# A change to a kernel

A Trainium2 kernel in Tile for eight cores. Each change is traced through the code before it is run; then its result is given, and at the end why.

## The inputs

From the reference program:

~~~python
kernel_name = 'mk_seq_preln_d1_jaxref_r8_ee266e'
~~~

The reference program's inputs, by name, type and shape, before any split over the cores:

~~~text
L0_attn_x: bfloat16 [16, 256, 256]
L0_attn_w_q_down: bfloat16 [192, 256]
L0_attn_q_norm_w: bfloat16 [192]
L0_attn_w_q_nope: bfloat16 [2048, 192]
L0_attn_w_q_rope: bfloat16 [1024, 192]
L0_attn_w_kv_down: bfloat16 [64, 256]
L0_attn_kv_norm_w: bfloat16 [64]
L0_attn_w_k_nope: bfloat16 [2048, 64]
L0_attn_w_v_up: bfloat16 [2048, 64]
L0_attn_w_k_rope: bfloat16 [64, 256]
L0_attn_w_o: bfloat16 [256, 2048]
L0_ffn_up_kernel: bfloat16 [256, 1024]
L0_ffn_up_bias: bfloat16 [1024]
L0_ffn_down_kernel: bfloat16 [1024, 256]
L0_ffn_down_bias: bfloat16 [256]
~~~

## The kernel

This version passes the check below.

~~~python
from contextlib import ExitStack
import numpy as np
import ml_dtypes
import concourse.bass as bass
import concourse.tile as tile
from concourse import mybir
from concourse.kernels.custom_comms.mesh import tile_mesh_allgather_device
ALL = ("core_a", "core_b", "hbm")
GROUPS = [list(range(8))]
F32 = mybir.dt.float32
BF = mybir.dt.bfloat16
I32 = mybir.dt.int32
U16 = mybir.dt.uint16
AF = mybir.ActivationFunctionType
OP = mybir.AluOpType
AX = mybir.AxisListType
SHIFT = 55.0
SCALE = 192.0 ** -0.5
def input_shard_spec():
    return {
        "L0_attn_x": (ALL, None, None),
        "L0_attn_w_v_up": (ALL, None),
        "L0_attn_w_o": (None, ALL),
        "L0_ffn_up_kernel": (None, ALL),
        "L0_ffn_down_kernel": (ALL, None),
    }
def _tables():
    inv = 1.0 / 10000.0 ** (np.arange(0, 64, 2, dtype=np.float32) / 64.0)
    fr = np.arange(256, dtype=np.float32)[:, None] * inv[None, :]
    cos, sin = np.cos(fr), np.sin(fr)
    q = np.stack([np.tile(cos.T, (4, 1)), np.tile(sin.T, (4, 1))], axis=1)
    k = np.stack([cos.reshape(2, 128, 32), sin.reshape(2, 128, 32)], axis=0)
    k = k.transpose(2, 1, 0, 3)
    k = np.ascontiguousarray(k).astype(np.float32).reshape(128, 128)
    first = np.concatenate([np.eye(128).astype(ml_dtypes.bfloat16).view(np.float32), k], axis=1)
    return np.ascontiguousarray(first), q.astype(ml_dtypes.bfloat16)
def kernel(tc, ins, outs):
    nc = tc.nc
    out = outs[0]
    x = ins["L0_attn_x"]
    cst_np, qtab_np = _tables()
    cst_d = nc.inline_tensor(cst_np, name="cst")
    qtab_d = nc.inline_tensor(qtab_np, name="qtab")
    with (
        tc.sbuf_pool(name="const", bufs=1) as cp,
        tc.sbuf_pool(name="work", bufs=2) as wk,
        ExitStack() as stack,
    ):
        early = ExitStack()
        banks = {}
        for name in ("o", "m0", "m1"):
            banks[name] = stack.enter_context(tc.psum_pool(name=f"ps_{name}", bufs=1))
        for name in ("s0", "s1", "s2", "s3"):
            banks[name] = early.enter_context(tc.psum_pool(name=f"ps_{name}", bufs=1))
        def C(shape, dt, name):
            return cp.tile(shape, dt, name=name)
        def bank(i, shape, dt, name):
            return banks[i].tile(shape, dt, name=name, tag="p")
        turn = [0]
        held = [None]
        def psm(shape, dt, name):
            turn[0] ^= 1
            return bank(held[0] or ("m1", "m0")[turn[0]], shape, dt, name)
        def pso(shape, dt, name):
            return bank("o", shape, dt, name)
        cst = C([128, 192], F32, "cst")
        ident = cst[:, 0:64].bitcast(BF)
        ktab = cst[:, 64:192].rearrange("p (t c d) -> p t c d", t=2, c=2)
        x_sb = C([128, 4, 256], BF, "x_sb")
        natq = C([96, 2, 256], BF, "natq")
        natk = C([128, 256], BF, "natk")
        wqp = C([128, 3104], BF, "wq")
        wq = wqp[:, 0:3072].rearrange("p (h e q) -> p h e q", h=8, e=2)
        wk_ = C([128, 8, 2, 64], BF, "wk_")
        wr = C([128, 8, 192], BF, "wr")
        qtab = C([128, 2, 256], BF, "qtab_sb")
        nw = C([128, 256], BF, "nw")
        upb = C([8, 128], BF, "upb")
        upw = C([128, 2, 128], BF, "upw")
        dnw = C([128, 256], BF, "dnw")
        wv = C([128, 2, 64], BF, "wv")
        wo = C([128, 2, 256], BF, "wo")
        dbias = C([128, 256], BF, "dbias")
        def row(name, n):
            return ins[name][:].rearrange("(a b) -> a b", a=1).broadcast_to([128, n])
        xr = x[:, :, :].rearrange("b (s p) h -> p (b s) h", p=128)
        nc.sync.dma_start(out=x_sb[:, 0:2, :], in_=xr[:, 0:2, :])
        nc.scalar.dma_start(out=cst[:], in_=cst_d[:, :])
        nc.sync.dma_start(out=natq[:], in_=ins["L0_attn_w_q_down"][:, :].rearrange("(a p) h -> p a h", p=96))
        nc.sync.dma_start(out=natk[0:64, :], in_=ins["L0_attn_w_kv_down"][:, :])
        nc.sync.dma_start(out=natk[64:128, :], in_=ins["L0_attn_w_k_rope"][:, :])
        nc.sync.dma_start(out=wr[:], in_=ins["L0_attn_w_q_rope"][:, :].rearrange("(r j) q -> r j q", j=8))
        nc.sync.dma_start(out=x_sb[:, 2:4, :], in_=xr[:, 2:4, :])
        nc.sync.dma_start(out=wq, in_=ins["L0_attn_w_q_nope"][:, :].rearrange("(h p e) q -> p h e q", p=128, e=2))
        nc.sync.dma_start(out=wk_[:], in_=ins["L0_attn_w_k_nope"][:, :].rearrange("(h p e) q -> p h e q", p=128, e=2))
        nc.gpsimd.dma_start(out=nw[:, 0:192], in_=row("L0_attn_q_norm_w", 192))
        nc.gpsimd.dma_start(out=nw[:, 192:256], in_=row("L0_attn_kv_norm_w", 64))
        nc.gpsimd.dma_start(out=dnw[:], in_=ins["L0_ffn_down_kernel"][:, :])
        nc.gpsimd.dma_start(out=upw[:], in_=ins["L0_ffn_up_kernel"][:, :].rearrange("(k p) f -> p k f", p=128))
        nc.sync.dma_start(out=qtab[:], in_=qtab_d[:, :, :])
        nc.sync.dma_start(out=wo[:], in_=ins["L0_attn_w_o"][:, :].rearrange("(k p) v -> p k v", p=128))
        nc.sync.dma_start(out=wv[:], in_=ins["L0_attn_w_v_up"][:, :].rearrange("(h v) l -> v h l", v=128))
        nc.sync.dma_start(out=upb[:], in_=ins["L0_ffn_up_bias"][:].rearrange("(a b) -> a b", a=8))
        nc.sync.dma_start(out=dbias[:], in_=row("L0_ffn_down_bias", 256))
        nshift = C([128, 1], F32, "nshift")
        eps5 = C([128, 1], F32, "eps5")
        eps6 = C([128, 1], F32, "eps6")
        nhalf = C([128, 4], F32, "nhalf")
        kt_tok = C([128, 4, 129], BF, "kt_tok")
        st = C([128, 4, 6], F32, "st")
        mv = C([128, 4, 2], F32, "mv")
        rs1 = C([128, 4], F32, "rs1")
        xn = C([128, 4, 256], BF, "xn")
        xnT = C([128, 2, 512], BF, "xnT")
        cqT = C([96, 2, 512], BF, "cqT")
        Kp = C([128, 512], BF, "Kp")
        ss = C([128, 4, 2], F32, "ss")
        rr = C([128, 4, 2], F32, "rr")
        wT = C([128, 2, 320], BF, "wT")
        junk = C([128, 256], BF, "junk")
        R = C([96, 2, 2, 16, 4, 8], BF, "R")
        M = C([96, 2, 1024], BF, "M")
        vcol = C([128, 8], F32, "vcol")
        pack = C([128, 768], BF, "pack")
        pall = C([128, 8, 768], BF, "pall")
        Qps, abs_, t1s, t3s = [], [], [], []
        for b in range(2):
            Qps.append(C([128, 4, 4, 256], BF, f"Qp{b}"))
            abs_.append(C([128, 2, 4, 256], BF, f"ab{b}"))
            t1s.append(C([128, 4, 256], BF, f"t1{b}"))
            t3s.append(C([128, 4, 256], BF, f"t3{b}"))
        def rsqrt_cols(dst, src, n, eps):
            nc.gpsimd.tensor_scalar(dst, src, eps, None, op0=OP.add)
            nc.gpsimd.tensor_tensor(dst, dst, nhalf[:, 0:n], op=OP.pow)
        def rsqrt_act(dst, src, n, eps):
            lt = wk.tile([128, n], F32, name="lt")
            nc.scalar.activation(lt[:], src, AF.Ln, bias=(eps5 if eps == 1e-5 else eps6)[:], scale=1.0)
            nc.scalar.activation(dst, lt[:], AF.Exp, scale=-0.5)
        def ln1_stats(b, parts=(0, 1)):
            for i in parts:
                t = 2 * b + i
                nc.vector.bn_stats(st[:, t, :], x_sb[:, t, :])
                nc.vector.bn_aggr(mv[:, t, :], st[:, t, :])
        def ln1_apply(b):
            rsqrt_act(rs1[:, 2 * b:2 * b + 2], mv[:, 2 * b:2 * b + 2, 1], 2, 1e-5)
            for t in (2 * b, 2 * b + 1):
                nc.vector.tensor_scalar(xn[:, t, :], x_sb[:, t, :], mv[:, t, 0:1], rs1[:, t:t + 1], op0=OP.subtract, op1=OP.mult)
        def down_weights():
            for kk in range(2):
                p = bank(("s0", "s1")[kk], [128, 320], BF, "wTp")
                cs = slice(kk * 128, kk * 128 + 128)
                for a in range(2):
                    nc.tensor.transpose(p[:, a * 96:a * 96 + 96], natq[:, a, cs], ident[0:96, 0:96])
                nc.tensor.transpose(p[:, 192:320], natk[:, cs], ident)
                nc.scalar.copy(wT[:, kk, :], p[:])
        def x_transposed(b):
            p = bank("m0", [128, 2, 256], BF, "xnTp")
            for i in range(2):
                for kk in range(2):
                    nc.tensor.transpose(p[:, kk, i * 128:i * 128 + 128], xn[:, 2 * b + i, kk * 128:kk * 128 + 128], ident)
            nc.vector.tensor_copy(xnT[:, :, b * 256:b * 256 + 256], p[:])
        def proj_mm(b, bk):
            pr = pso([128, 2, 512], F32, "pr")
            prs = [pr[:, i, 0:256] for i in range(2)]
            pk = bank(bk, [128, 2, 64], F32, "prk")
            for i in range(2):
                t = 2 * b + i
                for kk in range(2):
                    nc.tensor.matmul(prs[i], lhsT=xnT[:, kk, t * 128:t * 128 + 128], rhs=wT[:, kk, 0:256], start=(kk == 0), stop=(kk == 1))
            for i in range(2):
                t = 2 * b + i
                for kk in range(2):
                    nc.tensor.matmul(pk[:, i, :], lhsT=xnT[:, kk, t * 128:t * 128 + 128], rhs=wT[:, kk, 256:320], start=(kk == 0), stop=(kk == 1))
            return prs, pk
        def proj_norm(b, prs):
            for i in range(2):
                t = 2 * b + i
                nc.scalar.activation(junk[:, 0:192], prs[i][:, 0:192], AF.Square, scale=192.0 ** -0.5, accum_out=ss[:, t, 0:1])
                nc.scalar.activation(junk[:, 192:256], prs[i][:, 192:256], AF.Square, scale=0.125, accum_out=ss[:, t, 1:2])
            s2 = ss[:, 2 * b:2 * b + 2, :].rearrange("p t c -> p (t c)")
            r2 = rr[:, 2 * b:2 * b + 2, :].rearrange("p t c -> p (t c)")
            rsqrt_act(r2, s2, 4, 1e-6)
        def rope_k(b, pk):
            m1 = wk.tile([128, 2, 2, 32], F32, name="m1")
            m2 = wk.tile([128, 2, 2, 32], F32, name="m2")
            for i in range(2):
                prk = pk[:, i, :].rearrange("p (a d) -> p a d", a=2)
                cosb = ktab[:, i, 0:1, :].broadcast_to([128, 2, 32])
                sinb = ktab[:, i, 1:2, :].broadcast_to([128, 2, 32])
                nc.vector.tensor_tensor(m1[:, i], prk, cosb, op=OP.mult)
                nc.vector.tensor_tensor(m2[:, i], prk, sinb, op=OP.mult)
            kk_ = kt_tok[:, 2 * b:2 * b + 2, :]
            nc.gpsimd.tensor_tensor(kk_[:, :, 0:32], m1[:, :, 0, :], m2[:, :, 1, :], op=OP.subtract)
            nc.gpsimd.tensor_tensor(kk_[:, :, 32:64], m1[:, :, 1, :], m2[:, :, 0, :], op=OP.add)
        cqs = [C([128, 192], BF, f"cq{t}") for t in range(4)]
        def latents_q(b, prs):
            for i in range(2):
                nc.vector.scalar_tensor_tensor(cqs[2 * b + i][:], prs[i][:, 0:192], rr[:, 2 * b + i, 0:1], nw[:, 0:192], op0=OP.mult, op1=OP.mult)
        def latents_qT(b, p2):
            for i in range(2):
                for c in range(2):
                    nc.tensor.transpose(p2[:, c, i * 128:i * 128 + 128], cqs[2 * b + i][:, c * 96:c * 96 + 96], ident)
            nc.vector.tensor_copy(cqT[:, :, b * 256:b * 256 + 256], p2[:])
        def latents_kv(b, prs):
            for i in range(2):
                t = 2 * b + i
                nc.vector.scalar_tensor_tensor(kt_tok[:, t, 64:128], prs[i][:, 192:256], rr[:, t, 1:2], nw[:, 192:256], op0=OP.mult, op1=OP.mult)
        def keys(b, p3):
            for i in range(2):
                nc.tensor.transpose(p3[:, i * 128:i * 128 + 128], kt_tok[:, 2 * b + i, 0:128], ident)
            nc.scalar.copy(Kp[:, b * 256:b * 256 + 256], p3[:])
        def rope_weights_mm(c, bk):
            pb = bank(bk, [96, 8, 128], BF, "pb")
            for j in range(8):
                nc.tensor.transpose(pb[:, j, :], wr[:, j, c * 96:c * 96 + 96], ident)
            return pb
        def rope_weights_out(c, a, pb, copy):
            sv = pb[:].rearrange("p j (h a d) -> p a h d j", h=16, a=2)
            copy(R[:, c, a], sv[:, a])
        def absorbed_weights(c, bk):
            pa = bk()
            for J in range(8):
                for e in range(2):
                    for h2 in range(2):
                        ps = slice(64 * h2, 64 * h2 + 64)
                        o = J * 384 + e * 192 + c * 96
                        nc.tensor.matmul(pa[h2][:, J * 64:J * 64 + 64], lhsT=wqp[ps, o:o + 128], rhs=wk_[ps, J, e, :], start=(e == 0), stop=(e == 1))
            Mv = M[:, c, :].rearrange("p (j h l) -> p j h l", j=8, h=2)
            for h2 in range(2):
                nc.scalar.copy(Mv[:, :, h2, :], pa[h2][0:96, :].rearrange("p (j l) -> p j l", j=8))
        def rope_mm(b, g, dst):
            bs = slice(b * 256, b * 256 + 256)
            for a in range(2):
                for c in range(2):
                    l = R[:, c, a, 4 * g:4 * g + 4].rearrange("p h d j -> p (h d j)")
                    nc.tensor.matmul(dst[:, a, :], lhsT=l, rhs=cqT[:, c, bs], start=(c == 0), stop=(c == 1))
            return dst
        def rope_out(b, g, dst):
            nc.scalar.copy(abs_[b][:, :, g, :], dst)
        def rope_rot(b, g2, eng=None):
            gs = slice(2 * g2, 2 * g2 + 2)
            A, B = abs_[b][:, 0, gs, :], abs_[b][:, 1, gs, :]
            t1, t3 = t1s[b], t3s[b]
            cosb = qtab[:, 0:1, :].broadcast_to([128, 2, 256])
            sinb = qtab[:, 1:2, :].broadcast_to([128, 2, 256])
            t2 = wk.tile([128, 2, 256], BF, name="t2")
            t4 = wk.tile([128, 2, 256], BF, name="t4")
            Q = Qps[b]
            first = False
            eng = eng or nc.vector
            def place(a, e, ta, tb, op):
                for h4 in range(4):
                    ps = slice(32 * h4, 32 * h4 + 32)
                    dst = Q[32 * a:32 * a + 32, h4, gs, :]
                    if first:
                        (nc.gpsimd if h4 == 3 else nc.vector).tensor_tensor(dst, ta[ps, gs], tb[ps], op=op)
                    else:
                        if h4 == 0:
                            e.tensor_tensor(ta[:, gs], ta[:, gs], tb[:], op=op)
                        (nc.gpsimd if h4 % 2 else nc.sync).dma_start(out=dst, in_=ta[ps, gs])
            nc.vector.tensor_tensor(t1[:, gs], A, cosb, op=OP.mult)
            nc.vector.tensor_tensor(t2[:], B, sinb, op=OP.mult)
            if first:
                place(0, nc.vector, t1, t2, OP.subtract)
            eng.tensor_tensor(t3[:, gs], B, cosb, op=OP.mult)
            eng.tensor_tensor(t4[:], A, sinb, op=OP.mult)
            if not first:
                place(0, nc.vector, t1, t2, OP.subtract)
            place(1, eng, t3, t4, OP.add)
        def latent_mm(b, jj, dst):
            bs = slice(b * 256, b * 256 + 256)
            for j in range(2):
                J = jj * 2 + j
                for c in range(2):
                    nc.tensor.matmul(dst[:, j, :], lhsT=M[:, c, J * 128:J * 128 + 128], rhs=cqT[:, c, bs], start=(c == 0), stop=(c == 1))
            return dst
        def latent_out(b, jj, dst, copy):
            Q2 = Qps[b][:, :, jj, :].rearrange("p (j e) q -> p e j q", e=2)
            for e in range(2):
                copy(Q2[64:128, e], dst[64 * e:64 * e + 64])
        def latent_pair_out(b, p, dst, copy):
            Q2 = Qps[b][:, :, 2 * p:2 * p + 2, :].rearrange("p (j e) g q -> p e g j q", e=2)
            for e in range(2):
                copy(Q2[64:128, e], dst[64 * e:64 * e + 64])
        wt_ = C([128, 16, 32], BF, "wt_")
        wa = C([128, 16, 32], BF, "wa")
        qa = C([128, 16, 32], BF, "qa")
        hi = C([128, 512], BF, "hi")
        lo = C([128, 512], BF, "lo")
        lo2 = C([128, 512], BF, "lo2")
        g4 = C([128, 16, 32], BF, "g4")
        g5 = C([128, 4, 128], BF, "g5")
        sclb = C([128, 16], BF, "sclb")
        iscb = C([128, 16], BF, "iscb")
        g5f = g5[:].rearrange("p a b -> p (a b)").bitcast(U16)
        wtf = wt_[:].rearrange("p a b -> p (a b)").bitcast(U16)
        def quant_a():
            pq = bank("s0", [128, 4, 128], BF, "pq")
            for kk in range(2):
                nc.tensor.transpose(pq[:, 2 + kk, :], dnw[:, kk * 128:kk * 128 + 128], ident)
            for kk in range(2):
                nc.tensor.transpose(pq[:, kk, :], upw[:, kk, :], ident)
            nc.vector.tensor_copy(wt_[:].rearrange("p a b -> p (a b)"), pq[:].rearrange("p a b -> p (a b)"))
        def quant_b():
            nc.vector.tensor_scalar(wa[:].rearrange("p a b -> p (a b)").bitcast(U16), wtf, 0x7FFF, None, op0=OP.bitwise_and)
            amax = C([128, 16], F32, "amax")
            nc.vector.tensor_reduce(amax[:], wa[:], axis=AX.X, op=OP.max)
            nc.vector.tensor_scalar(amax[:], amax[:], 1e-30, None, op0=OP.max)
            p2e = C([128, 16], F32, "p2e")
            nc.vector.tensor_scalar(p2e[:].bitcast(I32), amax[:].bitcast(I32), 0x7F800000, None, op0=OP.bitwise_and)
            nc.vector.tensor_scalar(sclb[:], p2e[:], 0.25, None, op0=OP.mult)
            isc = C([128, 16], F32, "isc")
            nc.vector.reciprocal(isc[:], sclb[:])
            nc.vector.tensor_copy(iscb[:], isc[:])
            nc.gpsimd.tensor_tensor(qa[:], wa[:], iscb[:].unsqueeze(2).broadcast_to([128, 16, 32]), op=OP.mult)
        def quant_c():
            qf = qa[:].rearrange("p a b -> p (a b)")
            nc.vector.tensor_scalar(lo[:], qf, 0.25, 0.5, op0=OP.is_ge, op1=OP.mult)
            nc.vector.tensor_scalar(lo2[:], qf, 0.75, 0.5, op0=OP.is_ge, op1=OP.mult)
            nc.vector.tensor_scalar(hi[:], qf, 1.0, None, op0=OP.max)
            nc.vector.tensor_scalar(hi[:].bitcast(U16), hi[:].bitcast(U16), 0x20, None, op0=OP.add)
            nc.vector.tensor_scalar(hi[:].bitcast(U16), hi[:].bitcast(U16), 0xFFC0, None, op0=OP.bitwise_and)
            nc.vector.tensor_scalar(hi[:], hi[:], 6.0, -1.0, op0=OP.min, op1=OP.add)
            nc.vector.tensor_scalar(g5f, wtf, 0x8000, None, op0=OP.bitwise_and)
            nc.gpsimd.tensor_tensor(lo[:], lo[:], lo2[:], op=OP.add)
            nc.gpsimd.tensor_tensor(hi[:], hi[:], lo[:], op=OP.add)
            nc.gpsimd.tensor_tensor(g4[:], hi[:].rearrange("p (a b) -> p a b", a=16), sclb[:].unsqueeze(2).broadcast_to([128, 16, 32]), op=OP.mult)
        def quant_d(pz):
            nc.vector.tensor_tensor(g5f, g5f, g4[:].rearrange("p a b -> p (a b)").bitcast(U16), op=OP.bitwise_or)
            for kk in range(4):
                nc.tensor.transpose(pz[:, kk, :], g5[:, kk, :], ident)
            nc.vector.tensor_copy(pack[:, 0:512], pz[:].rearrange("p a b -> p (a b)"))
        woT = C([128, 2, 256], BF, "woT")
        def value_weights_a(pw):
            for h in range(2):
                for kk in range(2):
                    nc.tensor.transpose(pw[:, h, kk * 128:kk * 128 + 128], wo[:, kk, h * 128:h * 128 + 128], ident)
            nc.vector.tensor_copy(woT[:], pw[:])
        def value_weights_b(pn):
            nc.tensor.matmul(pn[0:64, :], lhsT=wv[:, 0, :], rhs=woT[:, 0, :], start=True, stop=True)
            nc.tensor.matmul(pn[64:128, :], lhsT=wv[:, 1, :], rhs=woT[:, 1, :], start=True, stop=True)
            nc.scalar.copy(pack[:, 512:768], pn[:])
        def up_bias(vps):
            nc.tensor.transpose(vps[:], upb[:], ident[0:8, 0:8])
            nc.vector.tensor_copy(vcol[:], vps[:])
        warm = C([128, 512], BF, "warm")
        def keep_warm(n):
            pwm = bank("m1", [128, 512], F32, "pwm")
            for _ in range(n):
                nc.tensor.matmul(pwm[:], lhsT=warm[:, 0:128], rhs=warm[:], start=True, stop=True)
        ET = mybir.EngineType
        stack.enter_context(tc.manual_schedule(engines={ET.PE, ET.Activation, ET.DVE, ET.Pool}))
        nc.scalar.preload_act_table_set("natural_log_exp_and_others")
        nc.vector.memset(warm[:], 0.0)
        nc.vector.memset(eps5[:], 1e-5)
        nc.vector.memset(eps6[:], 1e-6)
        nc.vector.memset(nshift[:], -SHIFT)
        nc.vector.memset(wqp[:, 3072:3104], 0.0)
        nc.gpsimd.memset(nhalf[:], -0.5)
        nc.gpsimd.memset(kt_tok[:, :, 128:129], 1.0)
        V = nc.vector.tensor_copy
        A = nc.scalar.copy
        HB = [128, 2, 256]
        keep_warm(5)
        ln1_stats(0)
        ln1_apply(0)
        down_weights()
        keep_warm(1)
        x_transposed(0)
        ln1_stats(1, (0,))
        pb0 = rope_weights_mm(0, "s2")
        prs0, pk0 = proj_mm(0, "s3")
        for a in range(2):
            rope_weights_out(0, a, pb0, V)
        ln1_stats(1, (1,))
        quant_a()
        pb1 = rope_weights_mm(1, "s1")
        proj_norm(0, prs0)
        for a in range(2):
            rope_weights_out(1, a, pb1, A)
        keep_warm(2)
        latents_q(0, prs0)
        latents_qT(0, bank("m0", [96, 2, 256], BF, "p2"))
        latents_kv(0, prs0)
        rope_k(0, pk0)
        ln1_apply(1)
        r0 = rope_mm(0, 0, bank("s2", HB, F32, "pr2")[:])
        r1 = rope_mm(0, 1, bank("m1", HB, F32, "pr2")[:])
        rope_out(0, 0, r0)
        rope_out(0, 1, r1)
        def m_pair():
            t = pso([128, 2, 512], F32, "pa")
            return [t[:, 0], t[:, 1]]
        absorbed_weights(0, m_pair)
        x_transposed(1)
        rope_rot(0, 0)
        absorbed_weights(1, lambda: [bank(n, [128, 512], F32, "pa")[:] for n in ("s0", "s3")])
        keys(0, bank("s1", [128, 256], BF, "p3"))
        r2 = rope_mm(0, 2, bank("s2", HB, F32, "pr2")[:])
        r3 = rope_mm(0, 3, bank("m1", HB, F32, "pr2")[:])
        rope_out(0, 2, r2)
        rope_out(0, 3, r3)
        prs1, pk1 = proj_mm(1, "m0")
        proj_norm(1, prs1)
        rope_rot(0, 1)
        l0 = latent_mm(0, 0, bank("s0", HB, F32, "pl")[:])
        l1 = latent_mm(0, 1, bank("s3", HB, F32, "pl")[:])
        latent_out(0, 0, l0, A)
        latent_out(0, 1, l1, A)
        latents_q(1, prs1)
        latents_kv(1, prs1)
        rope_k(1, pk1)
        early.close()
        ps_s = stack.enter_context(tc.psum_pool(name="ps_s", bufs=2, reuse_waits="tile"))
        rl = C([128, 2, 4, 2, 4], F32, "rl")
        x2 = C([128, 4, 256], F32, "x2")
        xn2 = C([128, 4, 256], BF, "xn2")
        xn2T = C([128, 2, 512], BF, "xn2T")
        y = C([128, 4, 256], BF, "y")
        OT0 = C([128, 8, 256], BF, "OT0")
        OT1 = C([128, 8, 256], BF, "OT1")
        OTs = (OT0, OT1)
        Ps = {}
        Ons = {}
        def S(k, kt):
            b, g2, hp = k // 4, k % 4 // 2, k % 2
            if kt == 0:
                Ps[k] = wk.tile([128, 2, 2, 2, 256], BF, name="P", bufs=4)
            sc = ps_s.tile([128, 2, 512], F32, name="sc", tag="s")
            for i in range(2):
                nc.tensor.matmul(
                    sc[:, i, :], lhsT=Kp[:, b * 256 + kt * 128:b * 256 + kt * 128 + 128],
                    rhs=Qps[b][:, 2 * hp + i, 2 * g2:2 * g2 + 2, :].rearrange("p g q -> p (g q)"),
                    start=True, stop=True,
                )
            nc.scalar.activation(Ps[k][:, kt].rearrange("p h g q -> p (h g q)"), sc[:].rearrange("p h q -> p (h q)"), AF.Exp, bias=nshift[:], scale=SCALE)
        def AV(k):
            b, P = k // 4, Ps[k]
            Ons[k] = wk.tile([128, 2, 4, 64], BF, name="On", bufs=3)
            o = pso([128, 2, 512], F32, "o")
            ov = o[:, :, 0:260].rearrange("p t (h l) -> p t h l", h=4)
            for qt in range(2):
                for gi in range(2):
                    for hi_ in range(2):
                        for kt in range(2):
                            nc.tensor.matmul(
                                ov[:, qt, 2 * gi + hi_, :], lhsT=P[:, kt, hi_, gi, qt * 128:qt * 128 + 128],
                                rhs=kt_tok[:, 2 * b + kt, 64:129], start=(kt == 0), stop=(kt == 1),
                            )
            r = rl[:, b, k % 4, :, :]
            nc.vector.reciprocal(r, ov[:, :, :, 64])
            nc.vector.tensor_tensor(Ons[k][:], ov[:, :, :, 0:64], r.unsqueeze(3).broadcast_to([128, 2, 4, 64]), op=OP.mult)
        def T(k):
            b, g2, hp = k // 4, k % 4 // 2, k % 2
            pt = psm([128, 2, 2, 128], BF, "pt")
            for gi in range(2):
                for qt in range(2):
                    nc.tensor.transpose(pt[:, gi, qt, :], Ons[k][:, qt, 2 * gi:2 * gi + 2, :].rearrange("p h l -> p (h l)"), ident)
            OTv = OTs[b][:].rearrange("p (g h) q -> p g h q", h=2)
            nc.vector.tensor_copy(OTv[:, 2 * g2:2 * g2 + 2, hp, :], pt[:].rearrange("p j a q -> p j (a q)"))
        st2 = C([128, 4, 6], F32, "st2")
        mv2 = C([128, 4, 2], F32, "mv2")
        rs2 = C([128, 4], F32, "rs2")
        def oproj_mm(po, b, qt, J, first, last):
            nc.tensor.matmul(po, lhsT=OTs[b][:, J, qt * 128:qt * 128 + 128], rhs=pall[:, J, 512:768], start=first, stop=last)
        def oproj_group(po, k):
            g2, hp = k % 4 // 2, k % 2
            for qt in range(2):
                for gi in range(2):
                    oproj_mm(po[:, qt, :], 1, qt, 4 * g2 + 2 * gi + hp, k == 4 and gi == 0 and qt == 0, k == 7 and gi == 1 and qt == 1)
        def ln2_a(b, po, rsqrt):
            T = slice(2 * b, 2 * b + 2)
            nc.vector.tensor_tensor(x2[:, T, :], po[:], x_sb[:, T, :], op=OP.add)
            for t in (2 * b, 2 * b + 1):
                nc.vector.bn_stats(st2[:, t, :], x2[:, t, :])
            for t in (2 * b, 2 * b + 1):
                nc.vector.bn_aggr(mv2[:, t, :], st2[:, t, :])
            rsqrt(rs2[:, T], mv2[:, T, 1], 2, 1e-5)
            for t in (2 * b, 2 * b + 1):
                nc.vector.tensor_scalar(xn2[:, t, :], x2[:, t, :], mv2[:, t, 0:1], rs2[:, t:t + 1], op0=OP.subtract, op1=OP.mult)
            for t in (2 * b, 2 * b + 1):
                nc.gpsimd.tensor_tensor(x2[:, t, :], x2[:, t, :], dbias[:], op=OP.add)
        def ln2_b(b):
            p = psm([128, 2, 256], BF, "xnTp2")
            for qt in range(2):
                t = 2 * b + qt
                for kk in range(2):
                    nc.tensor.transpose(p[:, kk, qt * 128:qt * 128 + 128], xn2[:, t, kk * 128:kk * 128 + 128], ident)
            nc.vector.tensor_copy(xn2T[:, :, b * 256:b * 256 + 256], p[:])
        hTs = [C([128, 8, 256], BF, f"hT{b}") for b in range(2)]
        def up(b, f2, alloc):
            bs = slice(b * 256, b * 256 + 256)
            pu = alloc(HB, F32, "pu")
            for i in range(2):
                f = 2 * f2 + i
                for kk in range(2):
                    nc.tensor.matmul(pu[:, i, :], lhsT=pall[:, f, kk * 128:kk * 128 + 128], rhs=xn2T[:, kk, bs], start=(kk == 0), stop=(kk == 1))
            return pu
        def gelu(b, f2, pu):
            for i in range(2):
                f = 2 * f2 + i
                nc.scalar.activation(hTs[b][:, f, :], pu[:, i, :], AF.Gelu_apprx_tanh, bias=vcol[:, f:f + 1], scale=1.0)
        def down(b, pd, f2):
            for f in (2 * f2, 2 * f2 + 1):
                for qt in range(2):
                    nc.tensor.matmul(pd[:, qt, 0:256], lhsT=hTs[b][:, f, qt * 128:qt * 128 + 128], rhs=pall[:, f, 256:512], start=(f == 0), stop=(f == 7))
        def finish(b, pd):
            for qt in range(2):
                t = 2 * b + qt
                nc.vector.tensor_tensor(y[:, t, :], pd[:, qt, 0:256], x2[:, t, :], op=OP.add)
        S(0, 0)
        l2 = latent_mm(0, 2, bank("m1", HB, F32, "pl")[:])
        latents_qT(1, pso([96, 2, 256], BF, "p2"))
        quant_b()
        latent_out(0, 2, l2, A)
        S(0, 1)
        l3 = latent_mm(0, 3, bank("m0", HB, F32, "pl")[:])
        r01 = pso([128, 2, 2, 256], F32, "pr2")
        for i in range(2):
            rope_mm(1, i, r01[:, i])
        nc.scalar.copy(abs_[1][:, :, 0:2, :].rearrange("p a g q -> p g a q"), r01[:])
        latent_out(0, 3, l3, A)
        S(1, 0)
        rope_rot(1, 0)
        r2 = rope_mm(1, 2, bank("m1", HB, F32, "pr2")[:])
        r3 = rope_mm(1, 3, bank("m0", HB, F32, "pr2")[:])
        rope_out(1, 2, r2)
        rope_out(1, 3, r3)
        S(1, 1)
        quant_c()
        rope_rot(1, 1, nc.gpsimd)
        l01 = pso([128, 2, 2, 256], F32, "pl")
        for i in range(2):
            latent_mm(1, i, l01[:, i])
        latent_pair_out(1, 0, l01, A)
        keys(1, bank("m1", [128, 256], BF, "p3"))
        S(2, 0)
        quant_d(bank("m0", [128, 4, 128], BF, "pz"))
        value_weights_a(bank("m1", [128, 2, 256], BF, "pw"))
        S(2, 1)
        AV(0)
        value_weights_b(bank("m0", [128, 256], F32, "pn"))
        tile_mesh_allgather_device(tc, pall[:], pack[:], "R p f -> S p R f", replica_groups=GROUPS)
        l2 = latent_mm(1, 2, bank("m1", HB, F32, "pl")[:])
        S(3, 0)
        latent_out(1, 2, l2, A)
        T(0)
        AV(1)
        S(3, 1)
        l3 = latent_mm(1, 3, psm(HB, F32, "pl")[:])
        latent_out(1, 3, l3, A)
        AV(2)
        T(1)
        S(4, 0)
        T(2)
        S(4, 1)
        AV(3)
        up_bias(psm([128, 8], BF, "vps"))
        S(5, 0)
        T(3)
        S(5, 1)
        AV(4)
        S(6, 0)
        T(4)
        S(6, 1)
        AV(5)
        po0 = psm(HB, F32, "po")
        for qt in range(2):
            for J in range(8):
                oproj_mm(po0[:, qt, :], 0, qt, J, J == 0, J == 7)
        ln2_a(0, po0, rsqrt_act)
        S(7, 0)
        T(5)
        ln2_b(0)
        po1 = bank("m0", HB, F32, "po")
        held[0] = "m1"
        oproj_group(po1, 4)
        S(7, 1)
        AV(6)
        oproj_group(po1, 5)
        T(6)
        oproj_group(po1, 6)
        def s2(shape, dt, name):
            return ps_s.tile([128, 2, 512], dt, name=name, tag="s")[:, 0, :].rearrange("p (i q) -> p i q", i=2)
        us = [up(0, 0, s2)]
        AV(7)
        gelu(0, 0, us[0])
        us.append(up(0, 1, s2))
        gelu(0, 1, us[1])
        T(7)
        oproj_group(po1, 7)
        us.append(up(0, 2, s2))
        ln2_a(1, po1, rsqrt_cols)
        held[0] = None
        gelu(0, 2, us[2])
        us.append(up(0, 3, s2))
        gelu(0, 3, us[3])
        pd0 = pso([128, 2, 512], F32, "pd")
        for f2 in range(4):
            down(0, pd0, f2)
        ln2_b(1)
        finish(0, pd0)
        us = [up(1, 0, s2), up(1, 1, s2), up(1, 2, psm), up(1, 3, psm)]
        for f2 in range(4):
            gelu(1, f2, us[f2])
        pd1 = pso([128, 2, 512], F32, "pd")
        for f2 in range(4):
            down(1, pd1, f2)
        finish(1, pd1)
        yall = C([128, 8, 1024], BF, "yall")
        tile_mesh_allgather_device(tc, yall[:], y[:].rearrange("p t h -> p (t h)"), "R p f -> S p R f", replica_groups=GROUPS)
        for r in range(8):
            eng = nc.sync if r % 2 else nc.scalar
            eng.dma_start(
                out=out[2 * r:2 * r + 2, :, :].rearrange("b (s p) h -> p (b s) h", p=128),
                in_=yall[:, r, :].rearrange("p (t h) -> p t h", t=4),
            )
~~~

## The check

Each version is built for the chip and then run in the instruction-level simulator with its race detector on. The run must end, and the outputs must be finite and agree with the reference within bounds. A version can fail by a data race, a semaphore race, a deadlock, NaN or inf, wrong values, a read of memory that it has not written, or a refusal by the build. The simulator fills memory that was never written with NaN and refuses most reads of bytes that still belong to an earlier tile. Tile gives a tile its slot at its first write; tiles of one tag take their slots in the order in which the code first writes them, while other ready work may be reordered; a deadlock over slots is found when the kernel is built. The race detector takes semaphore waits and drains, with what follows from them, as order. Queue order serves between TensorE's matmuls and transposes, except in the row-tile case below; on another engine it does not order a compute instruction's write after an earlier compute instruction's read, whatever the distance. It also counts as data races, when nothing orders them, two engines on one PSUM bank and 32-partition quadrant, reads included; two matmuls from different row tiles of one tiling mode into one bank and quadrant; and two Pool instructions in which different Q7 cores both read or both write the same 16 partitions, the cores being counted from each operand's start partition. A wait on an engine's compute instruction covers its earlier compute instructions. Most reads of SBUF or PSUM bytes last written under another tensor's name are refused, padding included.

## Change 1, to the kernel above

~~~diff
--- before.py
+++ after.py
@@ -130,7 +130,7 @@
             t1s.append(C([128, 4, 256], BF, f"t1{b}"))
             t3s.append(C([128, 4, 256], BF, f"t3{b}"))
         def rsqrt_cols(dst, src, n, eps):
-            nc.gpsimd.tensor_scalar(dst, src, eps, None, op0=OP.add)
+            nc.vector.tensor_scalar(dst, src, eps, None, op0=OP.add)
             nc.gpsimd.tensor_tensor(dst, dst, nhalf[:, 0:n], op=OP.pow)
         def rsqrt_act(dst, src, n, eps):
             lt = wk.tile([128, n], F32, name="lt")
@@ -237,7 +237,7 @@
             return dst
         def rope_out(b, g, dst):
             nc.scalar.copy(abs_[b][:, :, g, :], dst)
-        def rope_rot(b, g2, eng=None):
+        def rope_rot(b, g2, eng=None, fast=False):
             gs = slice(2 * g2, 2 * g2 + 2)
             A, B = abs_[b][:, 0, gs, :], abs_[b][:, 1, gs, :]
             t1, t3 = t1s[b], t3s[b]
@@ -246,26 +246,19 @@
             t2 = wk.tile([128, 2, 256], BF, name="t2")
             t4 = wk.tile([128, 2, 256], BF, name="t4")
             Q = Qps[b]
-            first = False
             eng = eng or nc.vector
             def place(a, e, ta, tb, op):
                 for h4 in range(4):
                     ps = slice(32 * h4, 32 * h4 + 32)
                     dst = Q[32 * a:32 * a + 32, h4, gs, :]
-                    if first:
-                        (nc.gpsimd if h4 == 3 else nc.vector).tensor_tensor(dst, ta[ps, gs], tb[ps], op=op)
-                    else:
-                        if h4 == 0:
-                            e.tensor_tensor(ta[:, gs], ta[:, gs], tb[:], op=op)
-                        (nc.gpsimd if h4 % 2 else nc.sync).dma_start(out=dst, in_=ta[ps, gs])
+                    if h4 == 0:
+                        e.tensor_tensor(ta[:, gs], ta[:, gs], tb[:], op=op)
+                    (nc.gpsimd if fast and h4 % 2 else nc.sync).dma_start(out=dst, in_=ta[ps, gs])
             nc.vector.tensor_tensor(t1[:, gs], A, cosb, op=OP.mult)
             nc.vector.tensor_tensor(t2[:], B, sinb, op=OP.mult)
-            if first:
-                place(0, nc.vector, t1, t2, OP.subtract)
+            place(0, nc.vector, t1, t2, OP.subtract)
             eng.tensor_tensor(t3[:, gs], B, cosb, op=OP.mult)
             eng.tensor_tensor(t4[:], A, sinb, op=OP.mult)
-            if not first:
-                place(0, nc.vector, t1, t2, OP.subtract)
             place(1, eng, t3, t4, OP.add)
         def latent_mm(b, jj, dst):
             bs = slice(b * 256, b * 256 + 256)
@@ -301,15 +294,16 @@
             for kk in range(2):
                 nc.tensor.transpose(pq[:, kk, :], upw[:, kk, :], ident)
             nc.vector.tensor_copy(wt_[:].rearrange("p a b -> p (a b)"), pq[:].rearrange("p a b -> p (a b)"))
+        amax = C([128, 16], F32, "amax")
+        isc = C([128, 16], F32, "isc")
+        p2e = C([128, 16], F32, "p2e")
         def quant_b():
             nc.vector.tensor_scalar(wa[:].rearrange("p a b -> p (a b)").bitcast(U16), wtf, 0x7FFF, None, op0=OP.bitwise_and)
-            amax = C([128, 16], F32, "amax")
             nc.vector.tensor_reduce(amax[:], wa[:], axis=AX.X, op=OP.max)
+        def quant_b2():
             nc.vector.tensor_scalar(amax[:], amax[:], 1e-30, None, op0=OP.max)
-            p2e = C([128, 16], F32, "p2e")
             nc.vector.tensor_scalar(p2e[:].bitcast(I32), amax[:].bitcast(I32), 0x7F800000, None, op0=OP.bitwise_and)
             nc.vector.tensor_scalar(sclb[:], p2e[:], 0.25, None, op0=OP.mult)
-            isc = C([128, 16], F32, "isc")
             nc.vector.reciprocal(isc[:], sclb[:])
             nc.vector.tensor_copy(iscb[:], isc[:])
             nc.gpsimd.tensor_tensor(qa[:], wa[:], iscb[:].unsqueeze(2).broadcast_to([128, 16, 32]), op=OP.mult)
@@ -356,8 +350,8 @@
         nc.vector.memset(eps6[:], 1e-6)
         nc.vector.memset(nshift[:], -SHIFT)
         nc.vector.memset(wqp[:, 3072:3104], 0.0)
+        nc.gpsimd.memset(kt_tok[:, :, 128:129], 1.0)
         nc.gpsimd.memset(nhalf[:], -0.5)
-        nc.gpsimd.memset(kt_tok[:, :, 128:129], 1.0)
         V = nc.vector.tensor_copy
         A = nc.scalar.copy
         HB = [128, 2, 256]
@@ -392,8 +386,10 @@
             t = pso([128, 2, 512], F32, "pa")
             return [t[:, 0], t[:, 1]]
         absorbed_weights(0, m_pair)
+        quant_b()
         x_transposed(1)
-        rope_rot(0, 0)
+        rope_rot(0, 0, fast=True)
+        quant_b2()
         absorbed_weights(1, lambda: [bank(n, [128, 512], F32, "pa")[:] for n in ("s0", "s3")])
         keys(0, bank("s1", [128, 256], BF, "p3"))
         r2 = rope_mm(0, 2, bank("s2", HB, F32, "pr2")[:])
@@ -434,10 +430,10 @@
                     start=True, stop=True,
                 )
             nc.scalar.activation(Ps[k][:, kt].rearrange("p h g q -> p (h g q)"), sc[:].rearrange("p h q -> p (h q)"), AF.Exp, bias=nshift[:], scale=SCALE)
-        def AV(k):
+        def AV(k, alloc=None):
             b, P = k // 4, Ps[k]
             Ons[k] = wk.tile([128, 2, 4, 64], BF, name="On", bufs=3)
-            o = pso([128, 2, 512], F32, "o")
+            o = (alloc or pso)([128, 2, 512], F32, "o")
             ov = o[:, :, 0:260].rearrange("p t (h l) -> p t h l", h=4)
             for qt in range(2):
                 for gi in range(2):
@@ -468,24 +464,22 @@
             for qt in range(2):
                 for gi in range(2):
                     oproj_mm(po[:, qt, :], 1, qt, 4 * g2 + 2 * gi + hp, k == 4 and gi == 0 and qt == 0, k == 7 and gi == 1 and qt == 1)
-        def ln2_a(b, po, rsqrt):
-            T = slice(2 * b, 2 * b + 2)
-            nc.vector.tensor_tensor(x2[:, T, :], po[:], x_sb[:, T, :], op=OP.add)
-            for t in (2 * b, 2 * b + 1):
-                nc.vector.bn_stats(st2[:, t, :], x2[:, t, :])
-            for t in (2 * b, 2 * b + 1):
-                nc.vector.bn_aggr(mv2[:, t, :], st2[:, t, :])
-            rsqrt(rs2[:, T], mv2[:, T, 1], 2, 1e-5)
-            for t in (2 * b, 2 * b + 1):
-                nc.vector.tensor_scalar(xn2[:, t, :], x2[:, t, :], mv2[:, t, 0:1], rs2[:, t:t + 1], op0=OP.subtract, op1=OP.mult)
-            for t in (2 * b, 2 * b + 1):
-                nc.gpsimd.tensor_tensor(x2[:, t, :], x2[:, t, :], dbias[:], op=OP.add)
-        def ln2_b(b):
+        def ln2(b, po):
             p = psm([128, 2, 256], BF, "xnTp2")
             for qt in range(2):
                 t = 2 * b + qt
+                nc.vector.tensor_tensor(x2[:, t, :], po[:, qt, :], x_sb[:, t, :], op=OP.add)
+                nc.vector.bn_stats(st2[:, t, :], x2[:, t, :])
+                nc.vector.bn_aggr(mv2[:, t, :], st2[:, t, :])
+                rsqrt_cols(rs2[:, t:t + 1], mv2[:, t, 1:2], 1, 1e-5)
+            for qt in range(2):
+                t = 2 * b + qt
+                nc.vector.tensor_scalar(xn2[:, t, :], x2[:, t, :], mv2[:, t, 0:1], rs2[:, t:t + 1], op0=OP.subtract, op1=OP.mult)
                 for kk in range(2):
                     nc.tensor.transpose(p[:, kk, qt * 128:qt * 128 + 128], xn2[:, t, kk * 128:kk * 128 + 128], ident)
+            for qt in range(2):
+                t = 2 * b + qt
+                nc.gpsimd.tensor_tensor(x2[:, t, :], x2[:, t, :], dbias[:], op=OP.add)
             nc.vector.tensor_copy(xn2T[:, :, b * 256:b * 256 + 256], p[:])
         hTs = [C([128, 8, 256], BF, f"hT{b}") for b in range(2)]
         def up(b, f2, alloc):
@@ -508,99 +502,102 @@
             for qt in range(2):
                 t = 2 * b + qt
                 nc.vector.tensor_tensor(y[:, t, :], pd[:, qt, 0:256], x2[:, t, :], op=OP.add)
+        def s_pair(shape, dt, name):
+            return ps_s.tile(shape, dt, name=name, tag="s")
+        def s_one(shape, dt, name):
+            return ps_s.tile([128, 2, 512], dt, name=name, tag="s")[:, 0, :].rearrange("p (i q) -> p i q", i=2)
+        latents_qT(1, pso([96, 2, 256], BF, "p2"))
+        l2 = latent_mm(0, 2, bank("m1", HB, F32, "pl")[:])
+        latent_out(0, 2, l2, A)
+        quant_c()
         S(0, 0)
-        l2 = latent_mm(0, 2, bank("m1", HB, F32, "pl")[:])
-        latents_qT(1, pso([96, 2, 256], BF, "p2"))
-        quant_b()
-        latent_out(0, 2, l2, A)
-        S(0, 1)
-        l3 = latent_mm(0, 3, bank("m0", HB, F32, "pl")[:])
         r01 = pso([128, 2, 2, 256], F32, "pr2")
         for i in range(2):
             rope_mm(1, i, r01[:, i])
+        l3 = latent_mm(0, 3, bank("m0", HB, F32, "pl")[:])
+        S(0, 1)
         nc.scalar.copy(abs_[1][:, :, 0:2, :].rearrange("p a g q -> p g a q"), r01[:])
         latent_out(0, 3, l3, A)
         S(1, 0)
-        rope_rot(1, 0)
         r2 = rope_mm(1, 2, bank("m1", HB, F32, "pr2")[:])
         r3 = rope_mm(1, 3, bank("m0", HB, F32, "pr2")[:])
+        rope_rot(1, 0)
         rope_out(1, 2, r2)
         rope_out(1, 3, r3)
         S(1, 1)
-        quant_c()
-        rope_rot(1, 1, nc.gpsimd)
         l01 = pso([128, 2, 2, 256], F32, "pl")
         for i in range(2):
             latent_mm(1, i, l01[:, i])
         latent_pair_out(1, 0, l01, A)
+        quant_d(bank("m1", [128, 4, 128], BF, "pz"))
+        value_weights_a(bank("m0", [128, 2, 256], BF, "pw"))
         keys(1, bank("m1", [128, 256], BF, "p3"))
         S(2, 0)
-        quant_d(bank("m0", [128, 4, 128], BF, "pz"))
-        value_weights_a(bank("m1", [128, 2, 256], BF, "pw"))
+        value_weights_b(bank("m0", [128, 256], F32, "pn"))
+        tile_mesh_allgather_device(tc, pall[:], pack[:], "R p f -> S p R f", replica_groups=GROUPS)
+        rope_rot(1, 1)
         S(2, 1)
         AV(0)
-        value_weights_b(bank("m0", [128, 256], F32, "pn"))
-        tile_mesh_allgather_device(tc, pall[:], pack[:], "R p f -> S p R f", replica_groups=GROUPS)
         l2 = latent_mm(1, 2, bank("m1", HB, F32, "pl")[:])
         S(3, 0)
         latent_out(1, 2, l2, A)
         T(0)
+        S(3, 1)
         AV(1)
-        S(3, 1)
         l3 = latent_mm(1, 3, psm(HB, F32, "pl")[:])
         latent_out(1, 3, l3, A)
+        S(4, 0)
+        T(1)
         AV(2)
-        T(1)
-        S(4, 0)
+        S(4, 1)
         T(2)
-        S(4, 1)
         AV(3)
         up_bias(psm([128, 8], BF, "vps"))
         S(5, 0)
         T(3)
         S(5, 1)
         AV(4)
+        po0 = bank("m0", HB, F32, "po")
+        held[0] = "m1"
+        def po0_part(i):
+            for J in range(4 * (i % 2), 4 * (i % 2) + 4):
+                oproj_mm(po0[:, i // 2, :], 0, i // 2, J, J == 0, J == 7)
+        po0_part(0)
         S(6, 0)
         T(4)
+        po0_part(1)
         S(6, 1)
         AV(5)
-        po0 = psm(HB, F32, "po")
-        for qt in range(2):
-            for J in range(8):
-                oproj_mm(po0[:, qt, :], 0, qt, J, J == 0, J == 7)
-        ln2_a(0, po0, rsqrt_act)
+        po0_part(2)
         S(7, 0)
         T(5)
-        ln2_b(0)
+        po0_part(3)
+        S(7, 1)
+        ln2(0, po0)
+        AV(6)
         po1 = bank("m0", HB, F32, "po")
-        held[0] = "m1"
         oproj_group(po1, 4)
-        S(7, 1)
-        AV(6)
         oproj_group(po1, 5)
+        AV(7, s_pair)
         T(6)
+        us = [up(0, 0, s_one)]
         oproj_group(po1, 6)
-        def s2(shape, dt, name):
-            return ps_s.tile([128, 2, 512], dt, name=name, tag="s")[:, 0, :].rearrange("p (i q) -> p i q", i=2)
-        us = [up(0, 0, s2)]
-        AV(7)
         gelu(0, 0, us[0])
-        us.append(up(0, 1, s2))
+        us.append(up(0, 1, s_one))
+        T(7)
         gelu(0, 1, us[1])
-        T(7)
         oproj_group(po1, 7)
-        us.append(up(0, 2, s2))
-        ln2_a(1, po1, rsqrt_cols)
+        us.append(up(0, 2, s_one))
+        gelu(0, 2, us[2])
+        ln2(1, po1)
         held[0] = None
-        gelu(0, 2, us[2])
-        us.append(up(0, 3, s2))
+        us.append(up(0, 3, s_one))
         gelu(0, 3, us[3])
         pd0 = pso([128, 2, 512], F32, "pd")
         for f2 in range(4):
             down(0, pd0, f2)
-        ln2_b(1)
         finish(0, pd0)
-        us = [up(1, 0, s2), up(1, 1, s2), up(1, 2, psm), up(1, 3, psm)]
+        us = [up(1, 0, s_one), up(1, 1, s_one), up(1, 2, psm), up(1, 3, psm)]
         for f2 in range(4):
             gelu(1, f2, us[f2])
         pd1 = pso([128, 2, 512], F32, "pd")
~~~

### Trace

1. Hunks in order.
 - `rsqrt_cols`: the eps add moves from Pool to VectorE.
 - `rope_rot`: dead `first` branches go, a `fast` flag is added, DMAs are on `nc.sync` unless fast, and place(0) comes before the t3/t4 products.
 - `quant_b` is split into `quant_b` and `quant_b2`; amax, isc and p2e are hoisted.
 - The two Pool memsets swap.
 - `quant_b`, `rope_rot(0,0,fast=True)` and `quant_b2` are placed around `x_transposed(1)`.
 - `AV` gains `alloc`.
 - `ln2_a`/`ln2_b` merge into `ln2`, always using `rsqrt_cols`.
 - The main sequence is reordered: banks o, m0, m1 and tag "s"; po0 built in four parts; AV(7) placed in tag "s".

2. `rsqrt_cols`. VectorE writes `rs2[:, t:t+1]` = mv2+eps, then Pool runs pow in place with `nhalf[:, 0:1]`. All three operands are [128,1] F32 in SBUF, so Pool never meets PSUM. nhalf is memset at the start over all 4 columns. The next reader, the `tensor_scalar` writing xn2, is on VectorE. Each handover crosses engines inside tracked tiles, so waits are generated. The column for t+1 is a different address. Pool cores work on the same start partition throughout, so no cross-core overlap arises.

3. `rope_rot`. place(0) does t1 := t1−t2 on VectorE at h4==0, then four DMAs from `ta[32h4:32h4+32, gs]` to `Q[32a.., h4, gs]`. Does moving place(0) earlier disturb t3/t4? Those read A, B and the tables, never t1 or t2. The tags t2 and t4 have two slots over four calls; call 3 needs the subtract/add of call 1, which is earlier on VectorE. In the last call eng is VectorE instead of Pool; all operands start at partition 0. Sync DMAs wait on the h4==0 result through the tile. This closes.

4. Quantizer. wt_ comes from `quant_a`, before `quant_b`. wa and amax are written in `quant_b`; `quant_b2` clamps amax, then writes p2e, sclb, isc, iscb, qa. `quant_c` reads qa, sclb (through g4) and wtf, and comes after. `quant_d` ORs g4 into g5f after `quant_c`. Each name is written before its first read, and the hoisted `C(...)` calls keep the same sizes. In Pool order, qa follows the `fast` DMA issues, which wait only for VectorE subtract and add instructions that precede iscb. No ring forms.

5. Bank o: pr of proj_mm(1) is read by latents_q(1)/latents_kv(1), before p2. Then p2 is copied to cqT by VectorE, r01 is written by PE, copied by ACT after the S(0,1) exp, and l01 follows. Could ACT wait on something behind it? The S(0,1) exp needs PE's S(0,1), which follows r01 and l3 in PE order; neither of those needs the exp. l3 needs m0, whose prk was read by rope_k(1). r01 needs cqT for b=1, produced by latents_qT(1) just before.

6. Banks m0 and m1 in the middle.
 - m1: l2 → r2 → pz → p3 → l2(1).
 - m0: l3 → r3 → pw → pn → T(0).
 - Every evacuation is emitted before the next first write: latent_out(0,2), rope_out(1,2), the pack copy, the Kp copy; and latent_out(0,3), rope_out(1,3), woT, pack.
 - psm then toggles: T(0) m0, l3 m1, T(1) m0, T(2) m1, vps m0, T(3) m1. po0 takes m0 after vcol is copied.
 - Setting `held[0]="m1"` sends T(4), T(5), ln2's p, T(6), T(7) to m1. po1 takes m0 only after ln2(0) has read po0.

7. Are P and On recycled too early? P has 4 slots: S(4,0) needs AV(0), S(5,0) AV(1), S(6,0) AV(2), S(7,0) AV(3); all are emitted earlier. On has 3: AV(3) needs T(0), AV(4) T(1), AV(5) T(2), AV(6) T(3), AV(7) T(4). All precede.

8. Tag "s", two slots, each 2×512 F32 = two banks. S takes 16 tiles, so S(7,0) is slot 0 and S(7,1) slot 1. AV(7) takes slot 0 after S(7,0)'s exp; up(0,0) slot 1 after S(7,1)'s exp; up(0,1) slot 0 after AV(7)'s reciprocal and product; up(0,2) slot 1 after gelu(0,0); up(0,3) slot 0 after gelu(0,1); up(1,0) slot 1 after gelu(0,2); up(1,1) slot 0 after gelu(0,3). Each release is emitted earlier. PSUM total remains 2+1+1+4 = 8 banks. The AV view reads columns 0:260 only, all written by its matmuls.

9. po0 accumulation. Parts 0 and 1 run qt=0 with J 0–3 and 4–7; parts 2 and 3 run qt=1 likewise. The start for qt=1 clears the whole bank's bits, which the Trainium skill's PSUM page says happens without clearing data. By then qt=0 has had its J=7, so nothing more is added to it. The interposed T(4), AV(5) and T(5) write m1 and o. OT0 is complete after T(3), before part 0, and pall's arrival is a tracked dependency.

10. po1: one start at k=4, gi=0, qt=0. The first qt=1 write then meets clear bits and overwrites. Groups 5, 6, 7 follow T(5), T(6), T(7). No other start falls in m0 before group 7 ends; ln2(0)'s transposes go to m1.

11. `ln2`. Could VectorE read po[:,0] while PE still writes po[:,1] in the bank? All of po0's matmuls precede the read in program order, and Tile's bank-level dependency serializes a same-bank pair across engines within the tile. x2 + dbias on Pool comes after bn_stats and the xn2 read, with a cross-engine wait. Transposes into p read xn2 before the copy to xn2T, and up(0,0) comes after that. Only one PSUM input feeds the x2 add.

12. S data and the gather. S(4) needs rope_rot(1,0), l01 and keys(1); S(6) needs rope_rot(1,1), latent_out(1,2) and (1,3): all earlier. pack columns 0:512 (quant_d) and 512:768 (value_weights_b) precede the gather. Does rope_rot(1,1) after the gather close a cross-core ring? The gather reads only pack, which does not depend on rope_rot(1,1); the gather's inner lines are not printed.

13. Last stretch: ln2(1)'s p uses m1, then `held` is None; up(1,2) and up(1,3) take m0 and m1 in toggle order, after po1 and p have been read. pd0 uses o after AV(6). vcol is ready, and rsqrt on ACT is no longer needed between gelus.

14. Forecast: no fault found. The riskiest new access is AV(7) taking a score slot, closed by S(7,0)'s exp being emitted before it and by its own reads being emitted before up(0,1). Next is po0 split in parts, closed by qt=0 finishing J=7 before qt=1 starts. A pass is expected.

Verdict before the run: it passes the check (chance of passing: 86 in 100).

### Result

The version passed the check.

## Why change 1 passed

A near version deadlocked:

~~~text
concourse.bass_interp.DeadlockException: Deadlock detected!
Tile pt_898 (needed by I-899, InstMatmult from kernel.py::454) is waiting for a slot of tag 'p' of pool 'ps_m0' (bufs=1); all of that tag's slots are held by po_845.
If the tiles on a line above must be live at the same time, raise bufs= for their tag or give some of them another tag.
Core 0, ins I-900, InstMatmult from kernel.py::454 deadlocked waiting for instruction I-899, InstMatmult from kernel.py::454 to start in instruction I-900
Core 0, ins I-901, InstMatmult from kernel.py::454 deadlocked waiting for instruction I-899, InstMatmult from kernel.py::454 to start in instruction I-901
[cut]
~~~

From that version to this one:

~~~diff
--- before.py
+++ after.py
@@ -558,5 +558,6 @@
         S(5, 1)
         AV(4)
-        po0 = psm(HB, F32, "po")
+        po0 = bank("m0", HB, F32, "po")
+        held[0] = "m1"
         def po0_part(i):
             for J in range(4 * (i % 2), 4 * (i % 2) + 4):
@@ -576,5 +577,4 @@
         AV(6)
         po1 = bank("m0", HB, F32, "po")
-        held[0] = "m1"
         oproj_group(po1, 4)
         oproj_group(po1, 5)
~~~

The risky place is `po0`, which now stays open while other work runs. Its four parts are spread over `S(6, 0)`, `T(4)`, `S(6, 1)`, `AV(5)`, `S(7, 0)` and `T(5)`, and it holds the only slot of `ps_m0` until `ln2(0, po0)` has read it. `psm` alternates m0 and m1 unless `held[0]` is set.

In the near version `po0 = psm(...)` is the seventh `psm` call and takes m0. `T(4)` then takes m1, and `T(5)` asks for m0. The message agrees: `pt_898`, needed by I-899, waits for tag 'p' of `ps_m0`, held by `po_845`. The message gives no k, but by the count `T(5)` is the only `pt` that asks for m0 while `po0` is open. `po0_part(3)` comes after `T(5)` on the TensorE queue, and `ln2(0, po0)` after both, so the release stands behind the waiting transposes.

Here `po0 = bank("m0", HB, F32, "po")` and `held[0] = "m1"` stand together before `po0_part(0)`. `T(4)`, `T(5)` and the transposes of `ln2(0, po0)` all go to m1, and nothing asks for m0 before `po1`, after that read. The rule, from the code (`bufs=1`, and `tc.manual_schedule` with `ET.PE` in its engines) and the message: where `manual_schedule` fixes an engine's order, a one-slot tag cannot be requested on it ahead, in program order, of the read that frees it, when that read needs work queued behind the request on the same engine.

On a chip. No chip run of this version is shown, and a pass in the simulator leaves that open.

The trace in hindsight. The forecast was right. Step 6 decided it: "Setting `held[0]="m1"` sends T(4), T(5), ln2's p, T(6), T(7) to m1", with m0 going to `po1` only after `po0` is read. No step that the forecast rests on is false; in step 13 the words "no longer" are wrong, since before the change `ln2_a(1, po1, rsqrt_cols)` already kept that rsqrt off ACT, and `rsqrt_act` of `ln2_a(0, ...)` stood before the first gelu. Recounting the `psm` calls confirms the toggle order, and that `up(1, 2, psm)`, the thirteenth call, takes m0. The two slots of tag "s" and the eight PSUM banks also recount.

Step 14 ranked AV(7) in a score slot first, while the near run shows that the m0 pin was the tighter place; step 6 had already closed that one. Step 12 rested partly on the unprinted body of the gather and said so. The result settles that doubt, and the AV(7) slot, for the simulator only.

To carry over. When an accumulator in a one-slot PSUM pool is split across other work, list every alternating allocation between its first write and its last read, and check which bank each one gets. The line that pins those allocations elsewhere must come before the first of them that would take the accumulator's bank.
